# A change to a kernel

A Trainium2 kernel in raw Bass. Each change is traced through the code before it is run; then its result is given, and at the end why.

## The inputs

From the reference program:

~~~python
kernel_name = 'mk_flamingo_gated_d4_seqx_r4_3e9163'
~~~

The reference program's inputs, by name, type and shape:

~~~text
x: float32 [4, 512, 256]
ctx_1024: float32 [4, 64, 256]
mask_BxSxS2_bk1: bool [4, 512, 64]
mask_BxS_ik1: int32 [4, 512]
g_xattn: float32 [4]
g_ffn: float32 [4]
L0_xattn_Wq: float32 [256, 1024]
L0_xattn_Wk: float32 [256, 1024]
L0_xattn_Wv: float32 [256, 1024]
L0_xattn_Wo: float32 [1024, 256]
L0_xattn_bo: float32 [256]
L0_ffn_clip_x: float32 [1]
L0_ffn_clip_down: float32 [1]
L0_ffn_w_gate: float32 [704, 256]
L0_ffn_w_up: float32 [704, 256]
L0_ffn_w_down: float32 [256, 704]
L1_xattn_Wq: float32 [256, 256]
L1_xattn_bq: float32 [256]
L1_xattn_Wk: float32 [256, 256]
L1_xattn_bk: float32 [256]
L1_xattn_Wv: float32 [256, 256]
L1_xattn_bv: float32 [256]
L1_ffn_gate_w: float32 [8, 256]
L1_ffn_lb_bias: float32 [8]
L1_ffn_w1: float32 [8, 256, 256]
L1_ffn_w2: float32 [8, 256, 256]
L1_ffn_cfc: float32 [256, 256]
L1_ffn_cproj: float32 [256, 256]
L2_xattn_Wq: float32 [256, 256]
L2_xattn_bq: float32 [256]
L2_xattn_Wk: float32 [256, 256]
L2_xattn_bk: float32 [256]
L2_xattn_Wv: float32 [256, 256]
L2_xattn_bv: float32 [256]
L2_xattn_Wfc: float32 [256, 256]
L2_xattn_bfc: float32 [256]
L2_ffn_w_gate: float32 [256, 8]
L2_ffn_w_expert: float32 [256, 256]
L2_ffn_b_expert: float32 [256]
L3_xattn_ln_l_w: float32 [256]
L3_xattn_ln_l_b: float32 [256]
L3_xattn_ln_c_w: float32 [256]
L3_xattn_ln_c_b: float32 [256]
L3_xattn_Wq: float32 [256, 1024]
L3_xattn_Wkv: float32 [256, 2048]
L3_xattn_Wo: float32 [1024, 256]
L3_xattn_bo: float32 [256]
L3_ffn_router_w: float32 [256, 8]
L3_ffn_w1: float32 [8, 256, 256]
L3_ffn_w2: float32 [8, 256, 256]
L3_ffn_shared_gate_up: float32 [256, 512]
L3_ffn_shared_down: float32 [256, 256]
L3_ffn_shared_gate_w: float32 [256, 1]
~~~

## The kernel

This version passes the check below. Parts that the changes do not touch are left out, as marked.

~~~python
from contextlib import ExitStack
import numpy as np
import concourse.bass as bass
from concourse import mybir
ALU = mybir.AluOpType
ACT = mybir.ActivationFunctionType
AX = mybir.AxisListType
F32 = mybir.dt.float32
F32R = mybir.dt.float32r
BF16 = mybir.dt.bfloat16
U32 = mybir.dt.uint32
I32 = mybir.dt.int32
U8 = mybir.dt.uint8
I8 = mybir.dt.int8
P = 128
D = 256
KD = D // P
NB, S = 4, 512
TB = S // P
# ... lines 20 to 25 left out
FQ = 704
NFQ = (FQ + P - 1) // P
RFQ = FQ - (NFQ - 1) * P
# ... lines 29 to 43 left out
def start_of(pipe, stage):
    return sum(PRE[pipe][s] + NB * PER[pipe][s] for s in range(stage))
def wq_fills(stage):
    return start_of("pt", stage) + (2 if stage == 0 else 0)
class Block:
    def __init__(self, u, i=None):
        self.u, self.i = u, i
    def scaled(self, k, plus=0):
        return self.u * k + plus if self.i is None else self.i * (2 * k) + (self.u * k + plus)
    def fill(self, pipe, stage, k=0):
        first = start_of(pipe, stage) + PRE[pipe][stage] + k
        return self.scaled(PER[pipe][stage], first), (first + self.u * PER[pipe][stage]) % 2
def layers_kernel(nc, I, out):
    ctx = ExitStack()
    with ctx:
# ... lines 59 to 67 left out
        work = sb("work", [P, 4096])
        with nc.sbuf_tensor("xnT", [P, 2, KD, S], F32) as xnT, nc.sbuf_tensor("area1", [P, 16384], F32) as area1, nc.sbuf_tensor("area2", [P, 12288], F32) as area2, \
                nc.sbuf_tensor("area3", [P, 9216], F32) as area3:
            pass
        xlo = sb("xlo", [P, 2, KD, S], F32R)
# ... lines 73 to 75 left out
        xnTR = sb("xnTR", [P, 2, 2, KD * S], F32R)
# ... lines 77 to 79 left out
        hidR = sb("hidR", [P, 2, 2, 2 * S], F32R)
# ... lines 81 to 83 left out
        ident = sb("ident", [P, P])
        identb = sb("identb", [P, P], BF16)
        ones = sb("ones", [P, P])
# ... lines 87 to 122 left out
        th = sb("th", [P, TB, NE + 1])
# ... lines 124 to 127 left out
        qs = sb("qs", [P, 16])
        qw = sb("qw", [P, 4, NFQ])
# ... lines 130 to 139 left out
        hmax = sb("hmax", [P, NB * NFQ])
        pt = [ctx.enter_context(nc.psum_tensor(f"pt{i}", [P, 512], F32)) for i in range(2)]
        sh = [ctx.enter_context(nc.psum_tensor(f"sh{i}", [P, 1024], F32)) for i in range(2)]
        ob = [ctx.enter_context(nc.psum_tensor(f"ob{i}", [P, 512], F32)) for i in range(2)]
        gu = [(sh[0][:, 0:512], sh[0][:, 512:1024]), (sh[1][:, 0:512], sh[1][:, 512:1024]),
              (ob[0][:, :], ob[1][:, :]), (pt[0][:, :], pt[1][:, :])]
        xin = work[:, 0:2 * D]
        prob = [work[:, i * 1024:(i + 1) * 1024] for i in range(2)]
        probT = work[:, 2048:3072]
        prob1 = [work[:, i % 2 * 1024 + i // 2 * TB * C:i % 2 * 1024 + (i // 2 + 1) * TB * C] for i in range(NB)]
        mx1, sm1, rsm1 = ([a[:, 0, i * TB:(i + 1) * TB] for i in range(NB)] for a in (mx, sm, rsm))
        BY_POOL, BY_DVE = (1, 4), (0, 2, 3, 5)
        gate_t = [work[:, i * S:(i + 1) * S] for i in range(4)]
        hq = [work[:, i * 2048:i * 2048 + NFQ * S // 2].bitcast(BF16) for i in range(2)]
# ... lines 154 to 160 left out
        kT16 = work[:, 0:2048]
        vD16 = area2[:, 8192:12288].rearrange("p (m b j c) -> p m b j c", m=MI, b=NB, j=2)
        wqT16 = work[:, 2048:4096]
        xn_all = area1[:, 0:4096]
        hall = area1[:, 4096:16384].rearrange("p (f t) -> p f t", f=NFQ)
        qnat = area3[:, 0:NFQ * D * 2 + KD * FQ]
        qint = area3[:, 4608:6912].bitcast(BF16)
        wgT = area3[:, 0:NFQ * P].bitcast(BF16).rearrange("p (k f) -> p k f", k=KD)
        wuT = area3[:, NFQ * P:2 * NFQ * P].bitcast(BF16).rearrange("p (k f) -> p k f", k=KD)
        wdT = area3[:, 2 * NFQ * P:3 * NFQ * P].bitcast(BF16).rearrange("p (f d) -> p f d", f=NFQ)
        sdb = area3[:, 2304:2560]
        xqT = area3[:, 6912:8960].bitcast(BF16).rearrange("p (k t) -> p k t", k=KD)
        xqi = work[:, 0:2048].bitcast(BF16)
        x8 = area1[:, 0:1024].bitcast(I8)
        back_y = work[:, :].rearrange("p (i c) -> p i c", i=2)[:, :, 1536:2048]
        h8 = [area3[:, 2560 + i * 768:3328 + i * 768].bitcast(I8) for i in range(2)]
        w1h = [area2[:, 8192 + i * 512:8704 + i * 512] for i in range(7)]
        class Fold:
            def __init__(self, kT, wT, bq, A, cb, V, Vt=None):
                self.kT, self.wT, self.bq, self.A, self.cb, self.V, self.Vt = kT, wT, bq, A, cb, V, Vt
        xn_done = area1[:, 0:4096]
        fold2 = Fold(kT=xn_done[:, 0:512], wT=[xn_done[:, 512:1024]], bq=xn_done[:, 1024:1280],
                     A=area3[:, 8192:8704], cb=area3[:, 8704:8960], V=area2[:, 8192:9216])
        fold4 = Fold(wT=[xn_done[:, 1280 + i * 512:1792 + i * 512] for i in range(3)], kT=xn_done[:, 2816:3328],
# ... lines 185 to 206 left out
        sorted_x = work[:, 0:8 * ROW].rearrange("p (i q c) -> p i q c", i=4, q=2)
        hpair = [work[:, 2064 + i * 512:2576 + i * 512] for i in range(2)]
        wide = [work[:, 3088 + i * 320:3408 + i * 320].rearrange("p (j e) -> p j e", e=NE) for i in range(2)]
        ej, valid, dump, rowi, woff, back_to = (work[:, 3728 + i * NJ:3728 + (i + 1) * NJ] for i in range(6))
        rowi, woff, back_to = rowi.bitcast(I32), woff.bitcast(I32), back_to.bitcast(U32)
        back_row = work[:, 3968:4048].rearrange("p (r j) -> p r j", r=2)
        per_e = work[:, 4048:4080].rearrange("p (r e) -> p r e", r=4)
        upto = wide[1][:, NE:2 * NE, :]
        sgw = work[:, 4080:4096]
        ypair = [xn[:, i % 2 * 512:(i % 2 + 1) * 512] for i in range(NPAIR - 2)] + [work[:, i * 512:(i + 1) * 512] for i in range(2)]
# ... lines 217 to 222 left out
        for u, (_, tiles) in last_sums.items():
# ... lines 224 to 252 left out
        pt_full, pt_moved = sem("pt_full"), sem("pt_moved")
# ... lines 254 to 263 left out
        act_done = {1: sem("act_done1")}
# ... lines 265 to 273 left out
        def moe_rings(name, n):
            return {s: [sem(f"{name}{s}_{i}") for i in range(n)] for s in (3, 7)}
# ... lines 276 to 287 left out
        q_inv, q_int, q_diag = map(sem, "q_inv q_int q_diag".split())
        q_amax, q_top, q_scaled = map(sem, "q_amax q_top q_scaled".split())
        x_clip, h_clip, x_int, hq_ready = map(sem, "x_clip h_clip x_int hq_ready".split())
        gu_full, gu_half = map(sem, "gu_full gu_half".split())
        gu_out, gu_mul, hall_zero = map(sem, "gu_out gu_mul hall_zero".split())
        bias_made = sem("bias_made")
        def xt(b, j):
            return x[:, bass.ds(b.scaled(TB * D, j * D), D)]
        def T1_fill(stage, k):
            return start_of("pt", stage) if k == 0 else straight[k - 1].fill("pt", stage, 1)[0]
        fill7, ahead, behind = {}, {}, {}
        def fills67():
            def at(where, t, *names):
                where[t] = where.get(t, ()) + names
            for u in range(NB - 1):
                at(ahead, 4 * u + 1, ("norm6", u + 1, 0), ("norm6", u + 1, 1))
                at(behind, 4 * u + 6, ("norm7", u, 0), ("norm7", u, 1))
# ... lines 305 to 308 left out
            for t in range(NT):
                for name in ahead.get(t, ()) + (("prob", t, 0), ("prob", t, 1)) + behind.get(t, ()):
# ... lines 311 to 317 left out
        def fills23():
            n = Block(NB - 1).fill("pt", 2)[0]
# ... lines 320 to 326 left out
        def fill1(stage, u, k):
            if stage == 2 and u == NB - 1:
                return fill3[(("exps",), ("moved", 0), ("moved", 1), ("weight", 0), ("weight", 1), ("weight", 2), ("weight", 3))[k]]
            return Block(u).fill("pt", stage, k)[0]
# ... lines 331 to 333 left out
        def score_fill(stage, u, j):
            if stage == 0 and u == 0 and j < 2:
                return SCORES0 + j, j
            return Block(u).fill("sh", stage, j)
        def prob_fill(stage, t, half):
            if stage == 6:
                return fill7["prob", t, half]
            b, j = t // TB, t % TB
            return Block(b).fill("pt", stage, half + 2 * j + (2 if j == 3 and b < 2 else 0) + (2 if b < 3 else 0))[0]
        def T0_fill(u):
            return 8 if u == 1 else Block(u - 2).fill("pt", 0, 8)[0]
        def x6_par(u):
            return ln7["norm6", u] % 2 if u < 3 else ln7["norm6", 1] % 2
        ln7 = {name: start_of("ln", 6) + i for i, name in enumerate(
# ... lines 348 to 357 stand in the diff
                sp.dma_start(dst, src).then_inc(s, 16)
            def load_columns(dst, src, s):
                sp.dma_start(dst, src, allow_slow_non_contiguous=True).then_inc(s, 16)
            def rows(w, k=KD):
                return w.rearrange("(k p) n -> p k n", p=P)
            def as3(a, k=KD):
                return a.rearrange("p (k n) -> p k n", k=k)
# ... lines 365 to 391 left out
            for w, n in ((0, "L0_ffn_w_gate"), (1, "L0_ffn_w_up")):
                a = qnat[:, w * NFQ * D:(w + 1) * NFQ * D].rearrange("p (c n) -> p c n", c=NFQ)
                load(a[:, 0:NFQ - 1, :], rows(I[n][0:(NFQ - 1) * P, :]), in_n)
                load(a[0:RFQ, NFQ - 1, :], I[n][(NFQ - 1) * P:FQ, :], in_n)
            load(as3(qnat[:, 2 * NFQ * D:2 * NFQ * D + KD * FQ]), rows(I["L0_ffn_w_down"]), in_n)
# ... lines 397 to 407 left out
            def moe(stage):
# ... lines 409 to 411 left out
                for i in range(NPAIR):
                    if i % 4 == 0:
                        _, row = nc.values_load_multi_w_load_instructions(
# ... lines 415 to 424 left out
                    for q in range(2):
                        sp.dma_start(sorted_x[:, i % 4, q, :], xg_rows[bass.ds(row[2 * (i % 4) + q], P), :]).then_inc(
# ... lines 427 to 429 left out
                for b in range(NB):
                    for h in range(2):
                        sp.dma_start(y_of[b][:, h * 1024:(h + 1) * 1024].rearrange("p (t c) -> p t c", t=TB // 2),
                                     yt[(2 * b + h) * S:(2 * b + h + 1) * S, :].rearrange("(t p w) d -> p t (w d)", p=P, w=2)).then_inc(
# ... lines 434 to 455 left out
        def _(pool):
# ... lines 457 to 463 left out
            ones_where(ident[:, :], ALU.not_equal, [[-1, P]], 1, 1.0, 0.0)
# ... lines 465 to 467 left out
            pool.memset(ones[:, :], 1.0).then_inc(const_made, 1)
# ... lines 469 to 507 left out
            def to_int(a, o, inv):
# ... lines 509 to 512 left out
                pool.tensor_scalar(o, a, MAGIC, None, ALU.subtract).then_inc(q_int, 1)
            for c in range(2 * NFQ + KD):
                if c in (2, 8):
                    split_x(2 if c == 2 else 3)
                if c < 2 * NFQ:
                    r = RFQ if c % NFQ == NFQ - 1 else P
                    to_int(qnat[0:r, c * D:(c + 1) * D], qint[0:r, c * D:(c + 1) * D],
                           qw[0:r, 1 + 2 * (c // NFQ), c % NFQ:c % NFQ + 1])
                else:
                    k, o = c - 2 * NFQ, 2 * NFQ * D + (c - 2 * NFQ) * FQ
                    to_int(qnat[:, o:o + FQ], qint[:, o:o + FQ], qd[:, 1, k:k + 1])
            for b in range(NB):
                block_rstd(NB + b, b)
            pool.wait_ge(o_full, start_of("o", 1))
# ... lines 527 to 536 stand in the diff
                pool.tensor_tensor(o, a, hi.bitcast(F32), ALU.subtract).then_inc(given, 1)
            def send(stage, b):
                pool.wait_ge(placed[stage], b + 1)
                for j in range(TB):
                    for w in range(2):
                        pool.indirect_dma_start(
                            xg_rows[:, :], bass.IndirectOffsetOnAxis(ap=dest[:, b % 2, 2 * j + w:2 * j + w + 1], axis=0),
                            xn_rows(stage, b)[:, j, :], None).then_inc(sent[stage][b % 2], 16)
            def give_back(stage):
                for i in range(NPAIR):
                    pool.wait_ge(idx_ready[stage], i + 1)
                    pool.wait_ge(y_moved[stage], i + 1)
                    for q in range(2):
                        pool.indirect_dma_start(
                            yt[:, :], bass.IndirectOffsetOnAxis(ap=back_to[:, 2 * i + q:2 * i + q + 1], axis=0),
# ... lines 552 to 625 left out
        def _(pe):
# ... lines 627 to 635 left out
            def transposes(n, slot, pieces, idn=None, cast=None, waited=False):
                if not waited:
                    pt_slot(n)
                for (r, c0, c1), src in pieces:
                    dst = pt[slot][:, :] if cast is None else pt[slot][:, :].bitcast(cast)
                    mm = pe.transpose(dst[0:r, c0:c1], src, (idn or ident)[0:src.shape[0], 0:src.shape[0]])
# ... lines 642 to 648 left out
            def first_norm_T(n0, count):
                pe.wait_ge(ln_done, count)
# ... lines 651 to 656 left out
                return xnT[:, (b.fill("ln", stage)[1] + 1) % 2]
            def wait_T(stage, u, k):
                if u == 0:
                    return
                pe.wait_ge(pt_moved, Block(u - 1).fill("pt", stage, k)[0] + 1)
            def T0(u):
                pe.wait_ge(ln_done, u + 1)
# ... lines 664 to 669 stand in the diff
                return mm
            def halves(n):
                pe.wait_ge(sh_half, HALVES(n))
            def scores16(stage, u, j):
                n, slot = score_fill(stage, u, j)
                sh_slot(n)
                if stage == 0 and u == 0:
                    halves(n - 2)
                if stage == 0 and u >= 1:
# ... lines 679 to 681 left out
                    for c in range(2):
# ... lines 683 to 685 left out
                        mm = product(sh[slot][:, c * 512:(c + 1) * 512], lhs, rhs)
# ... lines 687 to 690 left out
                if stage == 6 and u >= 1:
# ... lines 692 to 694 left out
                    for c in range(2):
                        q = slice(c * 512, (c + 1) * 512)
                        r = slice(u * 1024 + c * 512, u * 1024 + (c + 1) * 512)
                        mm = product(sh[slot][:, q], [m for k in range(KD) for m in (hi[:, k, t], hi[:, k, t], lo[:, k, t])],
# ... lines 699 to 701 left out
                for c in range(2):
                    mm = product(sh[slot][:, c * 512:(c + 1) * 512],
                                 [T(stage, Block(u))[:, k, j * P:(j + 1) * P] for k in range(KD)],
# ... lines 705 to 709 left out
            def fold16(stage, cT_, in_k, in_v, in_q, in_o, loads):
# ... lines 711 to 713 left out
                for w, given in ((wk16, in_k), (wv16, in_v)):
                    pe.wait_ge(given, loads)
                    for half in range(2):
# ... lines 717 to 719 left out
                        for q in range(4):
                            m = 4 * half + q
                            mm = product(sh[n % 2][:, q * NC_:(q + 1) * NC_],
# ... lines 723 to 766 left out
            def attend16(stage):
                def route(names):
                    for name in names:
# ... lines 770 to 777 left out
                        else:
                            counts(7, Block(name[1]), fill7[name])
# ... lines 780 to 786 left out
                for b in straight:
                    for j in range(TB):
# ... lines 789 to 804 left out
                        if stage == 6:
                            route(behind.get(t, ()))
# ... lines 807 to 812 left out
                        product(ob[slot][:, 0:D], [probT[:, m * P:(m + 1) * P] for m in range(MI)],
                                [valsO[:, (m * NB + b.u) * D:(m * NB + b.u + 1) * D] for m in range(MI)]
                                ).then_inc(o_full, 1)
            def fold_units(first, last):
                for u in range(first, min(last, KEYS6)):
# ... lines 818 to 829 left out
                    if u < 4 or 8 <= u < 12:
                        w = wk16 if u < 4 else wv6
                        for q in range(2):
                            m = 2 * (u % 4) + q
                            mm = product(o[:, q * NC_:(q + 1) * NC_],
                                         [w[:, k * INNER + m * P:k * INNER + (m + 1) * P] for k in range(KD)],
                                         [ctxnT[:, k, :] for k in range(KD)])
                    elif u < 8:
                        for q in range(4):
                            at = (q % 2) * INNER + (2 * (u - 4) + q // 2) * P
                            mm = pe.transpose(o[:, q * P:(q + 1) * P], wq16[:, at:at + P], ident[:, :])
# ... lines 841 to 846 left out
                for u in range(max(first, KEYS6), last, 2):
# ... lines 848 to 988 left out
            def logits7(u):
# ... lines 990 to 992 left out
                for j in range(TB):
                    mm = product(pt[n % 2][:, j * width:(j + 1) * width],
# ... lines 995 to 997 left out
            def counts(stage, b, n):
                slot = n % 2
                pe.wait_ge(hot_ready[stage], b.scaled(1, 1))
# ... lines 1001 to 1010 left out
            def moe(stage, r, width):
                w_up, w_back = (wA, wB) if stage == 3 else (wB, wA)
                def shared_up(b, parts=range(PER["sh"][stage])):
                    xT = [T(stage, Block(shared_order[stage][b.u]))[:, k, :] for k in range(KD)]
                    for f in parts:
                        n, slot = b.fill("sh", stage, f)
                        sh_slot(n)
                        for g in range(2):
# ... lines 1019 to 1022 left out
                            mm = product(sh[slot][:, g * S:(g + 1) * S], lhs, xT)
                        mm.then_inc(sh_full, 1)
                def shared_back(b):
                    w = cprojT if stage == 3 else down
                    pe.wait_ge(sh_taken, b.fill("sh", stage, PER["sh"][stage] - 1)[0] + 1)
                    for pair in range(2):
                        n, slot = b.fill("o", stage, pair)
                        o_slot(n)
                        for q in range(2):
                            j = 2 * pair + q
                            mm = product(ob[slot][:, q * D:(q + 1) * D],
                                         [shid[b.u % 2][:, f * S + j * P:f * S + (j + 1) * P] for f in range(2)],
# ... lines 1035 to 1064 left out
                def x_T(i):
# ... lines 1066 to 1068 left out
                    for q in range(2):
                        for k in range(KD):
                            mm = pe.transpose(pt[i % 2][:, (2 * q + k) * P:(2 * q + k + 1) * P],
                                              sorted_x[:, i % 4, q, k * P:(k + 1) * P], ident[:, :])
                    mm.then_inc(xT_full[stage], 1)
                def three(o, lhs, w, off, n):
                    for k in range(2):
                        for t, (a, b) in enumerate(((0, 0), (0, 1), (1, 0))):
                            mm = pe.matmul(o, lhs[:, a, k * P:(k + 1) * P], w[:, b, bass.ds(off + k * D, D)],
# ... lines 1078 to 1087 left out
                def h_T(i):
# ... lines 1089 to 1091 left out
                    for q in range(2):
                        for k in range(2):
                            mm = pe.transpose(sh[1][:, (i % 2) * 512 + (2 * q + k) * P:(i % 2) * 512 + (2 * q + k + 1) * P],
                                              hpair[i % 2][:, q * D + k * P:q * D + (k + 1) * P], ident[:, :])
# ... lines 1096 to 1151 left out
            pe.wait_ge(q_int, 14)
            for w in range(2):
                for k in range(KD):
                    transposes(n, n % 2,
                               [((P, c * P, c * P + (RFQ if c == NFQ - 1 else P)),
                                 qint[0:(RFQ if c == NFQ - 1 else P), (w * NFQ + c) * D + k * P:(w * NFQ + c) * D + (k + 1) * P])
# ... lines 1158 to 1160 left out
            for cs in (range(0, 4), range(4, NFQ)):
                transposes(n, n % 2,
                           [((RFQ if c == NFQ - 1 else P, (c - cs[0]) * D + h * P, (c - cs[0]) * D + (h + 1) * P),
                             qint[:, o + h * FQ + c * P:o + h * FQ + min((c + 1) * P, FQ)])
# ... lines 1165 to 1167 left out
            pe.wait_ge(q_diag, 1)
            for h in range(KD):
                mm = pe.matmul(pt[n % 2][:, h * P:(h + 1) * P], ones[:, :], xn[:, h * P:(h + 1) * P], start=True, stop=True)
            mm.then_inc(pt_full, 1)
            n += 1
            def largest(k):
                pe.wait_ge(q_amax, k + 1)
# ... lines 1175 to 1201 stand in the diff
            w4 = (w1h[3], *fold4.wT)
            def back(b):
                pe.wait_ge(hq_ready, b.u + 1)
                for pair in range(2):
                    n, slot = b.fill("o", 1, pair)
                    o_slot(n)
                    for q in range(2):
                        j = 2 * pair + q
                        for f in range(NFQ):
                            r = RFQ if f == NFQ - 1 else P
                            mm = pe.matmul(ob[slot][:, q * D:(q + 1) * D],
                                           hq[b.u % 2][0:r, f * S + j * P:f * S + (j + 1) * P],
                                           wdT[0:r, f, :], start=(f == 0), stop=(f == NFQ - 1))
                    mm.then_inc(o_full, 1)
            pe.wait_ge(gu_half, 4 + NB * len(BY_DVE) - 2)
            fold1(2, 0, *w2)
            pe.wait_ge(gu_half, 4 + NB * len(BY_DVE))
            pe.wait_ge(gu_out, 2 + NB * len(BY_POOL))
# ... lines 1220 to 1241 left out
            for b in straight:
                router(5, b, 1, NE, 2)
                for pair in range(2):
                    n, slot = b.fill("o", 5, pair)
                    o_slot(n)
                    for q in range(2):
                        j = 2 * pair + q
                        mm = product(ob[slot][:, q * D:(q + 1) * D],
# ... lines 1250 to 1260 left out
            for u, (o, tiles) in last_sums.items():
                pe.wait_ge(y_in[2 * u + 1], 32)
                pe.wait_ge(o_added, straight[EARLY if u < NB - 1 else NB - 1].fill("o", 7, 1)[0] + 1)
                for q, j in enumerate(tiles):
                    mm = product(o[:, q * D:(q + 1) * D], [scale_mats[u, j, 0], scale_mats[u, j, 1], ident[:, :]],
# ... lines 1266 to 1268 left out
        def _(act):
# ... lines 1270 to 1288 left out
            def exps0(i, first, last):
                act.wait_ge(shifted[0], 2 * i + (2 if last > H // 2 else 1))
                for h in range(first, last):
                    p = prob[i % 2][:, h * C:(h + 1) * C]
                    a = act.activation(p, p, ACT.Exp, bias=mx[:, i % 2, h:h + 1], accum_out=sm[:, i % 2, h:h + 1])
                if last == H:
                    a.then_inc(exped[0], 1)
            def fold16(stage):
                n0 = start_of("sh", stage)
                p0 = wq_fills(stage)
                for e in range(4):
                    act.wait_ge(sh_full, n0 + e + 1)
                    src = sh[(n0 + e) % 2][:, 0:512]
                    if e < 2:
                        act.activation(kT16[:, e * 1024:e * 1024 + 512], src, ACT.Copy, scale=DH ** -0.5).then_inc(sh_half, 1)
# ... lines 1304 to 1320 left out
                act.copy(qs[:, 14:16], clips[:, :]).then_inc(gates_ready, 1)
# ... lines 1322 to 1346 left out
            def attend6():
                def exps(i):
                    act.wait_ge(sh_taken, Block(i // TB).fill("sh", 6, i % TB)[0] + 1)
# ... lines 1350 to 1365 left out
                for b in straight:
                    for j in range(TB):
# ... lines 1368 to 1386 left out
                        if i == 6:
                            act.wait_ge(sh_full, Block(1).fill("sh", 6, 3)[0] + 1)
# ... lines 1389 to 1395 left out
            def route_moves(names):
                for name in names:
# ... lines 1398 to 1405 left out
                    elif name[0] == "logits":
# ... lines 1407 to 1411 left out
                        act.activation(th[:, :, NE:NE + 1], src[:, :, NE:NE + 1], ACT.Tanh, scale=0.5).then_inc(pt_moved, 1)
# ... lines 1413 to 1428 left out
            def fold_moves(first, last):
                for u in range(first, last):
# ... lines 1431 to 1436 left out
                    if u < 4:
                        a = act.activation(kT6[:, u * 512:(u + 1) * 512], src, ACT.Copy, scale=DH ** -0.5)
# ... lines 1439 to 1457 left out
            def attend1(stage):
# ... lines 1459 to 1478 left out
                for b in straight:
                    n = fill1(stage, b.u, 0)
                    move(n, n % 2, probT[0:C, (b.u % 2) * S:(b.u % 2) * S + S], r=C)
# ... lines 1482 to 1499 left out
            def logits_move3(u):
# ... lines 1501 to 1506 left out
                act.activation(th[:, :, 0:NE], src, ACT.Tanh, scale=0.5).then_inc(pt_moved, 1)
# ... lines 1508 to 1514 left out
            def moe(stage, width):
                def shared_act(b, parts=range(PER["sh"][stage])):
                    for f in parts:
# ... lines 1518 to 1523 left out
                        else:
                            if b.u == 0:
                                act.activation(hpair[f], sh[slot][:, 0:S], ACT.Tanh, scale=0.5).then_inc(gate_act, 1)
                            else:
                                act.activation(hpair[f], sh[slot][:, 0:S], ACT.Silu).then_inc(gate_act, 1)
# ... lines 1529 to 1548 left out
                for i in range(NPAIR + 3):
# ... lines 1550 to 1554 left out
                    if 1 <= i < NPAIR + 1:
# ... lines 1556 to 1562 left out
                        else:
                            act.activation(hpair[m % 2], u, ACT.Silu).then_inc(h_ready[7], 1)
# ... lines 1565 to 1592 left out
            for w, wT in ((0, wgT), (1, wuT)):
                for k in range(KD):
                    move(n, n % 2, wT[:, k, 0:FQ], cols_=FQ, cast=BF16)
# ... lines 1596 to 1600 left out
            act.copy(wdT[0:RFQ, 5, :], pt[n % 2][:, :].bitcast(BF16)[0:RFQ, D:2 * D]).then_inc(pt_moved, 1)
            n += 1
            move(n, n % 2, sdb, cols_=D)
            n += 1
            def x_integers(b):
                act.wait_ge(x_clip, b + 1)
                if b >= 2:
                    act.wait_ge(pt_full, n + b - 1)
                act.copy(xqi[:, (b % 2) * 1024:(b % 2) * 1024 + 1024],
# ... lines 1610 to 1625 stand in the diff
                    slot = (b.u * NFQ + f) % 4
                    r = RFQ if f == NFQ - 1 else P
                    act.wait_ge(gu_full, b.scaled(NFQ, f + 1))
                    if (f - 4) % NFQ in BY_POOL:
                        act.wait_ge(gu_mul, b.scaled(2, BY_POOL.index((f - 4) % NFQ) + 1 + (0 if f < 4 else 2)))
# ... lines 1631 to 1639 stand in the diff
                if b >= 2:
                    act.wait_ge(o_full, straight[b - 2].fill("o", 1, 1)[0] + 1)
                act.copy(hq[b % 2], h8[b % 2]).then_inc(hq_ready, 1)
            def fold1(stage, part):
                m = start_of("sh", 1) + PRE["sh"][1] - 6 + (0 if stage == 2 else 3) + part
                F = folds[stage]
                bk = cols[:, 2:4] if stage == 2 else cols[:, 6:8]
# ... lines 1647 to 1657 left out
                else:
                    act.activation(F.A, src[:, 0:512], ACT.Copy, scale=-D ** -0.5)
                    a = act.activation(F.cb, src[:, 512:512 + NC_], ACT.Copy, scale=-D ** -0.5)
# ... lines 1661 to 1663 left out
            move(n, n % 2, fold2.wT[0])
# ... lines 1665 to 1668 left out
            for q in range(3):
                move(n + 1 + q, (n + 1 + q) % 2, fold4.wT[q])
# ... lines 1671 to 1692 left out
            for (u, j, w), mat in scale_mats.items():
                a = act.activation(mat, ident[:, :], ACT.Copy, scale=wK[:, u * TB + j, w:w + 1])
# ... lines 1695 to 1700 left out
        def _(dve):
            def tiles_of(b, t, k):
                return bass.ds(b.scaled(TB * k, t * k), k)
            def norm_stats(b, tile=None, tiles=TB, signal=None):
# ... lines 1705 to 1711 left out
                n = bass.ds(b.scaled(TB), tiles)
# ... lines 1713 to 1721 left out
            class Wrapped:
                def __init__(self, b):
                    self.b = b
                def scaled(self, k, plus=0):
                    if self.b.i is None or self.b.u == 0:
                        return Block((self.b.u + 1) % NB, self.b.i).scaled(k, plus)
                    return self.b.i * (-2 * k) + (2 * k + plus)
            def norm_next(stage, b, free):
                nxt = Wrapped(b)
                dve.wait_ge(ln_rstd, b.scaled(1, stage * NB + 2))
# ... lines 1732 to 1734 left out
            def xn_free(stage, b, k):
# ... lines 1736 to 1738 left out
                return b.scaled(per, start_of("pt", stage) + PRE["pt"][stage] - per + k + 1)
# ... lines 1740 to 1796 left out
            def extremes(b, first=0, end=TB):
                xb = x[:, (b.u * TB + first) * D:(b.u * TB + end) * D].rearrange("p (t d) -> p t d", t=end - first)
                for k, op in enumerate((ALU.max, ALU.min)):
                    dve.tensor_reduce(xmm[:, k, b.u * TB + first:b.u * TB + end], xb, AX.X, op)
            def shift0(i):
                n, slot = score_fill(0, i // TB, i % TB)
                for c in range(2):
# ... lines 1804 to 1811 left out
                    dve.tensor_reduce(mx[:, i % 2, c * H // 2:(c + 1) * H // 2], heads(p), AX.X, ALU.max,
# ... lines 1813 to 1924 left out
            def attend1(stage):
                def shift(b):
# ... lines 1927 to 1937 left out
                    dve.tensor_reduce(mx1[b.u], p, AX.X, ALU.min).then_inc(shifted[stage], 1)
# ... lines 1939 to 2123 left out
            def moe(stage):
                gate = gates[:, 5:6] if stage == 3 else gates[:, 7:8]
                def shared_hidden(b):
                    for f in range(2):
# ... lines 2128 to 2133 left out
                        dve.tensor_tensor(shid[b.u % 2][:, f * S:(f + 1) * S], sh[slot][:, S:2 * S], r,
                                          ALU.mult).then_inc(sh_taken, 1)
                def table():
                    count1, count, nblk, end = (per_e[:, i, :] for i in range(4))
# ... lines 2138 to 2146 left out
                    dve.tensor_scalar(count, count1, 1.0, None, ALU.add)
# ... lines 2148 to 2155 left out
                    dve.tensor_reduce(end, tmp[:, 0:NE, :], AX.X, ALU.add)
# ... lines 2157 to 2159 left out
                    dve.tensor_reduce(ej[:, :], ge, AX.X, ALU.add)
                    dve.tensor_tensor(tmp, ge, by_e(nblk), ALU.mult)
                    dve.drain()
                    dve.tensor_reduce(first, tmp, AX.X, ALU.add)
# ... lines 2164 to 2174 left out
                    dve.tensor_tensor(ge, ge, by_e(count), ALU.mult)
                    dve.drain()
                    dve.tensor_reduce(first, ge, AX.X, ALU.add)
# ... lines 2178 to 2183 left out
                def shared_sums(b):
                    of = Block(shared_order[stage][b.u])
# ... lines 2186 to 2188 left out
                def low_parts(first, last):
                    for g in range(first, last):
# ... lines 2191 to 2260 left out
            norm_stats(Block(0), lambda j: xin[:, j * D:(j + 1) * D], 2, c_var)
            dve.wait_ge(c_rstd, 1)
            apply_norm(xn_tile, lambda j: xin[:, j * D:(j + 1) * D], Block(0), 2).then_inc(c_done, 1)
# ... lines 2264 to 2270 left out
            def row_max(w):
                if w == 0:
                    dve.wait_ge(in_late, 16 * NLATE)
                    dve.wait_ge(in_n, 16 * 5)
                    dve.memset(qw[:, :, :], 1.0)
                    dve.drain()
                if w < 2:
                    a = qnat[:, w * NFQ * D:(w + 1) * NFQ * D].rearrange("p (c n) -> p c n", c=NFQ)
                    dve.tensor_reduce(qw[:, 2 * w, 0:NFQ - 1], a[:, 0:NFQ - 1, :], AX.X, ALU.max, apply_absolute_value=True)
                    dve.tensor_reduce(qw[0:RFQ, 2 * w, NFQ - 1:NFQ], a[0:RFQ, NFQ - 1, :], AX.X, ALU.max,
                                      apply_absolute_value=True)
                else:
                    dve.tensor_reduce(qd[:, 0, :], qnat[:, 2 * NFQ * D:2 * NFQ * D + KD * FQ].rearrange("p (k n) -> p k n", k=KD),
                                      AX.X, ALU.max, apply_absolute_value=True)
            def weight_scales():
                dve.drain()
                for a in (qw[:, 0, :], qw[:, 2, :], qd[:, 0, :]):
                    dve.tensor_scalar(a, a, 1.0 / QMAX, None, ALU.mult)
                dve.drain()
                for w in range(2):
                    dve.reciprocal(qw[:, 2 * w + 1, :], qw[:, 2 * w, :])
# ... lines 2292 to 2310 left out
            dve.tensor_reduce(qs[:, 0:1], xmm[:, :, :].rearrange("p k t -> p (k t)"), AX.X, ALU.max,
                              apply_absolute_value=True).then_inc(q_amax, 1)
            def scale_of(k):
                dve.wait_ge(q_top, k + 1)
                dve.tensor_reduce(qs[:, 2 + k:3 + k], ob[0][:, 0:P], AX.X, ALU.max)
                dve.tensor_scalar(qs[:, 8 + k:9 + k], qs[:, 14 + k:15 + k], 0.5, 0.5, ALU.mult, ALU.add)
                dve.drain()
                dve.tensor_tensor(qs[:, 8 + k:9 + k], qs[:, 8 + k:9 + k], qs[:, 2 + k:3 + k], ALU.mult)
                dve.drain()
                dve.tensor_scalar(qs[:, 4 + k:5 + k], qs[:, 8 + k:9 + k], 1.0 / QMAX, None, ALU.mult)
# ... lines 2321 to 2330 stand in the diff
                n = start_of("pt", 1) + 5 + b
                dve.wait_ge(pt_full, n + 1)
                dve.wait_ge(pt_moved, n)
# ... lines 2334 to 2368 stand in the diff
            fold_bias(4)
            scale_of(1)
            def quantise(b):
                if b >= 2:
                    dve.wait_ge(hq_ready, b - 1)
                dve.tensor_scalar(h8[b % 2].rearrange("p (f t) -> p f t", f=NFQ), hall[:, :, b * S:(b + 1) * S], qs[:, 7:8], None,
                                  ALU.mult).then_inc(h_clip, 1)
# ... lines 2376 to 2387 left out
            dve.tensor_scalar(sdb, sdb, qs[:, 5:6], gates[:, 4:5], ALU.mult, ALU.mult).then_inc(q_scaled, 1)
# ... lines 2389 to 2407 left out
            def route5(b):
# ... lines 2409 to 2413 left out
                softmax_probs(b.scaled(1, 1))
                dve.tensor_reduce(sr[:, 3, :], ws[:, :, :], AX.X, ALU.max)
# ... lines 2416 to 2422 left out
                dve.tensor_reduce(sr[:, 0, :], c3, AX.X, ALU.add)
# ... lines 2424 to 2446 left out
def kernel(**inputs):
# ... lines 2448 to 2457 left out
    out = nc.dram_tensor("out_0", (NB, S, D), F32, kind="ExternalOutput").ap()
# ... lines 2459 to 2461 left out
~~~

## The check

Each version is built for the chip and then run in the instruction-level simulator with its race detector on. The run must end, and the outputs must be finite and agree with the reference within bounds. A version can fail by a data race, a semaphore race, a deadlock, NaN or inf, wrong values, a read of memory that it has not written, or a refusal by the build. The simulator fills memory that was never written with NaN and refuses most reads of bytes that still belong to an earlier tile. The race detector takes semaphore waits and drains, with what follows from them, as order. Queue order serves between TensorE's matmuls and transposes, except in the row-tile case below; on another engine it does not order a compute instruction's write after an earlier compute instruction's read, whatever the distance. It also counts as data races, when nothing orders them, two engines on one PSUM bank and 32-partition quadrant, reads included; two matmuls from different row tiles of one tiling mode into one bank and quadrant; and two Pool instructions in which different Q7 cores both read or both write the same 16 partitions, the cores being counted from each operand's start partition. A wait on an engine's compute instruction covers its earlier compute instructions. Most reads of SBUF or PSUM bytes last written under another tensor's name are refused, padding included.

## Change 1, to the kernel above

~~~diff
--- before.py
+++ after.py
@@ -348,10 +348,6 @@
             (("norm6", 1), ("norm6", 2), ("norm7", 0), ("norm6", 3), ("norm7", 1), ("norm7", 2), ("norm7", 3)))}
         block = ctx.enter_context(nc.Block())
         straight = [Block(u) for u in range(NB)]
-        def blocks_of(eng, body):
-            with eng.Fori(0, NB // 2) as i:
-                for u in range(2):
-                    body(Block(u, i))
         @block.sync
         def _(sp):
             def load(dst, src, s):
@@ -527,10 +523,11 @@
             pool.memset(hall[:, NFQ - 1, :], 0.0).then_inc(hall_zero, 1)
             def gate_times_up(b):
                 for r, f in enumerate(BY_POOL):
-                    h = hall[:, f, bass.ds(b.scaled(S), S)]
+                    h = hall[:, f, b.u * S:(b.u + 1) * S]
                     pool.wait_ge(gu_out, b.scaled(2, 2 + r + 1))
                     pool.tensor_tensor(h, h, gate_t[(b.u * NFQ + f) % 4], ALU.mult).then_inc(gu_mul, 1)
-            blocks_of(pool, gate_times_up)
+            for b in straight:
+                gate_times_up(b)
             for b in range(NB):
                 block_rstd(2 * NB + b, b)
             def rest(o, a, hi, given):
@@ -664,6 +661,9 @@
                 for k in range(KD):
                     n = T0_fill(u) + k
                     transposes(n, n % 2, [((P, j * P, (j + 1) * P), xn[:, j * D + k * P:j * D + (k + 1) * P]) for j in range(TB)])
+            def warm(o, count):
+                for _ in range(count):
+                    pe.matmul(o[:, 0:P], ident[:, :], ones[:, :], start=True, stop=True)
             def product(o, lhs, rhs):
                 for k, (a, b) in enumerate(zip(lhs, rhs)):
                     mm = pe.matmul(o, a, b, start=(k == 0), stop=(k == len(lhs) - 1))
@@ -1175,27 +1175,36 @@
                 pe.transpose(ob[0][:, 0:P], qs[:, k:k + 1].broadcast_to([P, P]), ident[:, :]).then_inc(q_top, 1)
             pe.wait_ge(o_added, start_of("o", 1))
             largest(0)
-            for b in range(NB):
+            warm(sh[1], 12)
+            first_turn = n
+            def turn(b):
+                n = first_turn + b
                 pe.wait_ge(x_int, b + 1)
                 transposes(n, n % 2, [((P, k * S + j * P, k * S + (j + 1) * P),
                                        xqi[:, (b % 2) * 1024 + j * D + k * P:(b % 2) * 1024 + j * D + (k + 1) * P])
                                       for k in range(KD) for j in range(TB)], identb, BF16)
-                n += 1
-            pe.wait_ge(pt_moved, n - 3)
-            def gate_up(b):
-                for f in range(NFQ):
-                    if b.u == 0 and f == 3:
-                        pe.wait_ge(pt_moved, n)
-                    last, behind = (f - 4) % NFQ, f < 4
-                    if last in BY_POOL:
-                        pe.wait_ge(gu_out, b.scaled(2, BY_POOL.index(last) + 1 + (0 if behind else 2)))
-                    else:
-                        pe.wait_ge(gu_half, b.scaled(4, BY_DVE.index(last) + 1 + (0 if behind else 4)))
-                    for w, wT in ((0, wgT), (1, wuT)):
-                        mm = product(gu[(b.u * NFQ + f) % 4][w], [wT[:, k, f * P:(f + 1) * P] for k in range(KD)],
-                                     [xqT[:, k, bass.ds(b.scaled(S), S)] for k in range(KD)])
-                    mm.then_inc(gu_full, 1)
-            blocks_of(pe, gate_up)
+            def gate_up(b, f):
+                last, behind = (f - 4) % NFQ, f < 4
+                if last in BY_POOL:
+                    pe.wait_ge(gu_out, b.scaled(2, BY_POOL.index(last) + 1 + (0 if behind else 2)))
+                else:
+                    pe.wait_ge(gu_half, b.scaled(4, BY_DVE.index(last) + 1 + (0 if behind else 4)))
+                for w, wT in ((0, wgT), (1, wuT)):
+                    mm = product(gu[(b.u * NFQ + f) % 4][w], [wT[:, k, f * P:(f + 1) * P] for k in range(KD)],
+                                 [xqT[:, k, b.u * S:(b.u + 1) * S] for k in range(KD)])
+                mm.then_inc(gu_full, 1)
+            n += NB
+            turn(0)
+            turn(1)
+            pe.wait_ge(pt_moved, first_turn + 1)
+            gate_up(straight[0], 0)
+            turn(2)
+            gate_up(straight[0], 1)
+            turn(3)
+            gate_up(straight[0], 2)
+            pe.wait_ge(pt_moved, first_turn + NB)
+            for u in range(3, NB * NFQ):
+                gate_up(straight[u // NFQ], u % NFQ)
             pe.wait_ge(in_c, 16 * 9)
             n2 = start_of("pt", 2) - 6
             w2 = (fold2.wT[0], w1h[1], w1h[2])
@@ -1610,16 +1619,14 @@
                          x8[:, b * TB * D:(b + 1) * TB * D]).then_inc(x_int, 1)
             def xq_move(b):
                 full(n + b)
-                if b > 0:
-                    act.wait_ge(pt_moved, n + b)
                 act.copy(xqT[:, :, b * S:(b + 1) * S],
                          pt[(n + b) % 2][:, :].bitcast(BF16).rearrange("p (k t) -> p k t", k=KD)).then_inc(pt_moved, 1)
+            act.activation(th[:, 0, 0:1], ones[:, 0:1], ACT.Silu)
             x_integers(0)
             x_integers(1)
             xq_move(0)
             x_integers(2)
             x_integers(3)
-            xq_move(2)
             act.wait_ge(q_scaled, 1)
             def gate_silu(b):
                 for f in range(NFQ):
@@ -1631,9 +1638,10 @@
                     act.activation(gate_t[slot][0:r, :], gu[slot][0][0:r, :], ACT.Silu,
                                    scale=qw[0:r, 0, f:f + 1]).then_inc(act_done[1], 1)
                     if f in BY_POOL:
-                        act.activation(hall[:, f, bass.ds(b.scaled(S), S)], gu[slot][1], ACT.Copy,
+                        act.activation(hall[:, f, b.u * S:(b.u + 1) * S], gu[slot][1], ACT.Copy,
                                        scale=qw[:, 2, f:f + 1]).then_inc(gu_out, 1)
-            blocks_of(act, gate_silu)
+            for b in straight:
+                gate_silu(b)
             n = start_of("pt", 2) - 6
             def h_integers(b):
                 act.wait_ge(h_clip, b + 1)
@@ -2321,10 +2329,18 @@
                 dve.drain()
                 dve.reciprocal(qs[:, 6 + k:7 + k], qs[:, 4 + k:5 + k])
                 dve.drain()
+            dve.memset(hmax[:, :], 0.0).then_inc(gu_out, 2)
+            dve.wait_ge(q_int, 14)
+            dve.memset(wgT[:, :, FQ:NFQ * P], 0.0).then_inc(gu_mul, 2)
+            dve.drain()
+            dve.memset(wuT[:, :, FQ:NFQ * P], 0.0).then_inc(gu_half, 4)
             scale_of(0)
             dve.tensor_scalar(rstd[:, :], rstd[:, :], qs[:, 6:7], None, ALU.mult)
             dve.drain()
             for b in range(NB):
+                if b == 2:
+                    dve.tensor_scalar(qw[:, 0, :], qw[:, 0, :], qs[:, 4:5], None, ALU.mult)
+                    dve.tensor_scalar(qw[:, 2, :], qw[:, 2, :], qs[:, 4:5], None, ALU.mult).then_inc(q_scaled, 1)
                 apply_norm(lambda j: x8[:, (b * TB + j) * D:(b * TB + j + 1) * D],
                            lambda j: x[:, (b * TB + j) * D:(b * TB + j + 1) * D], straight[b], TB).then_inc(x_clip, 1)
             def xq_move(b):
@@ -2334,35 +2350,28 @@
                 dve.tensor_copy(xqT[:, :, b * S:(b + 1) * S],
                                 pt[n % 2][:, :].bitcast(BF16).rearrange("p (k t) -> p k t", k=KD)).then_inc(pt_moved, 1)
             xq_move(1)
-            dve.tensor_scalar(qw[:, 0, :], qw[:, 0, :], qs[:, 4:5], None, ALU.mult)
-            dve.tensor_scalar(qw[:, 2, :], qw[:, 2, :], qs[:, 4:5], None, ALU.mult).then_inc(q_scaled, 1)
-            dve.memset(hmax[:, :], 0.0).then_inc(gu_out, 2)
-            dve.wait_ge(q_int, 14)
-            dve.memset(wgT[:, :, FQ:NFQ * P], 0.0).then_inc(gu_mul, 2)
-            dve.drain()
-            dve.memset(wuT[:, :, FQ:NFQ * P], 0.0).then_inc(gu_half, 4)
-            xq_move(3)
             dve.wait_ge(hall_zero, 1)
-            with dve.Fori(0, NB // 2) as i:
-                def magnitude(n):
-                    b, f = Block(n // NFQ, i), n % NFQ
-                    done = sum(g <= f + 1 for g in BY_DVE)
-                    dve.wait_ge(gu_half, b.scaled(4, 4 + done))
-                    if f in BY_POOL or f + 1 in BY_POOL:
-                        dve.wait_ge(gu_mul, b.scaled(2, 2 + sum(g <= f + 1 for g in BY_POOL)))
-                    dve.tensor_reduce(hmax[:, bass.ds(b.scaled(NFQ, f), 2)], hall[:, f:f + 2, bass.ds(b.scaled(S), S)], AX.X,
-                                      ALU.max, apply_absolute_value=True)
-                for n in range(2 * NFQ):
-                    b, f = Block(n // NFQ, i), n % NFQ
-                    r = RFQ if f == NFQ - 1 else P
-                    if f in BY_DVE:
-                        dve.wait_ge(act_done[1], b.scaled(NFQ, f + 1))
-                        dve.scalar_tensor_tensor(hall[0:r, f, bass.ds(b.scaled(S), S)], gu[n % 4][1][0:r, :],
-                                                 qw[0:r, 2, f:f + 1], gate_t[n % 4][0:r, :],
-                                                 ALU.mult, ALU.mult).then_inc(gu_half, 1)
-                    if n >= 2 and n % 2 == 0:
-                        magnitude(n - 2)
-                magnitude(2 * NFQ - 2)
+            def magnitude(n):
+                b, f = straight[n // NFQ], n % NFQ
+                done = sum(g <= f + 1 for g in BY_DVE)
+                dve.wait_ge(gu_half, b.scaled(4, 4 + done))
+                if f in BY_POOL or f + 1 in BY_POOL:
+                    dve.wait_ge(gu_mul, b.scaled(2, 2 + sum(g <= f + 1 for g in BY_POOL)))
+                dve.tensor_reduce(hmax[:, b.u * NFQ + f:b.u * NFQ + f + 2], hall[:, f:f + 2, b.u * S:(b.u + 1) * S], AX.X,
+                                  ALU.max, apply_absolute_value=True)
+            for n in range(NB * NFQ):
+                b, f = straight[n // NFQ], n % NFQ
+                r = RFQ if f == NFQ - 1 else P
+                if f in BY_DVE:
+                    dve.wait_ge(act_done[1], b.scaled(NFQ, f + 1))
+                    dve.scalar_tensor_tensor(hall[0:r, f, b.u * S:(b.u + 1) * S], gu[n % 4][1][0:r, :],
+                                             qw[0:r, 2, f:f + 1], gate_t[n % 4][0:r, :],
+                                             ALU.mult, ALU.mult).then_inc(gu_half, 1)
+                if n in (0, 1):
+                    xq_move(2 + n)
+                if n >= 2 and n % 2 == 0:
+                    magnitude(n - 2)
+            magnitude(NB * NFQ - 2)
             dve.drain()
             dve.tensor_reduce(qs[:, 1:2], hmax[:, :], AX.X, ALU.max).then_inc(q_amax, 1)
             fold_bias(2)
~~~

### Trace

1. The hunks in order.
   - Setup: `blocks_of` (a two-trip loop) goes.
   - Pool: `gate_times_up` runs over `straight` on `hall` and `gate_t`, with `gu_out` and `gu_mul`.
   - PE: new `warm`, reading `ident` and `ones`.
   - PE: 12 warm matmuls into `sh[1][:, 0:128]`. The four x transposes (`turn`) interleave with `gate_up` units 0 to 2, touching `xqi`, `pt`, `xqT` and `gu`.
   - ACT: a one-element Silu into `th`; `xq_move(2)` leaves ACT. `gate_silu` is unrolled.
   - DVE: the three memsets move before `scale_of(0)`, and the `qw` scaling moves inside the norm loop.
   - DVE: `xq_move(2)` and `xq_move(3)` sit inside the unrolled gate loop.

2. Unrolling. With `i` None, `scaled(k, plus)` is `u*k + plus`. Pool waits on `gu_out` for 3, 4 at b=0 and 9, 10 at b=3. The increments are 2 from the memset and 2 per block, so 10 in all. `gu_half` starts at 4 and gains 4 per block, so 20, which is the later `4 + NB * len(BY_DVE)`. For unit 0, `(0-4)%6` is 2 and the wait is `gu_half` 2; unit 1 wants 3, unit 2 wants `gu_out` 2, unit 3 wants `gu_half` 4. A middle trip, b=2 f=4: last is 0, and the wait is 8+1+4 = 13, which is block 2's f=0 result (4+8+1). The counts hold.

3. Warm matmuls. Can anyone still read `sh[1]`? PE has passed `pe.wait_ge(o_added, start_of("o", 1))`. The stage 0 score reads by DVE feed the probabilities behind those outputs, so they are ordered. ACT's earlier reads precede its weight moves, for which PE's pt fills wait. `ones` and `ident` already served the diagonal matmul and the transposes. Each matmul is its own start/stop group, and the Trainium skill says matmuls complete in program order, so unit 1's overwrite of `sh[1]` is in order. This closes.

4. DVE memsets. Does the earlier `dve.wait_ge(q_int, 14)` close a cycle? `scale_of(0)` waits for `q_top`, which PE raises in `largest(0)` after its own `pe.wait_ge(q_int, 14)`. The requirement already stood there, so no cycle. The `wgT` padding is bf16 columns 704:768, words 352:384 and 736:768 of `area3`, inside `qnat` (words 0:4480). Pool's reads of it end with `q_int` 14. ACT's moves write columns 0:704 only.

5. `gu_out` now reaches 2 before `scale_of(0)` reads `ob[0]`. Can unit 2 overwrite `ob[0]` too early? PE reaches unit 2 after `turn(3)`, whose `x_int` 4 follows `x_clip` 4, which DVE raises after `scale_of(0)` and its drains. Closed.

6. `q_scaled`. ACT waits for 1 before reading `qw`. DVE's own first read of `qw[:, 2]` follows `act_done[1]`, which follows `q_scaled`. `qs[:, 4:5]` is behind a drain. Closed.

7. The preload Silu. `ones` reaches ACT through PE's diagonal matmul and the `pt_full` of the `sdb` move. The printed writes of `th` come in later stages, and any user in omitted lines cannot be checked.

8. Deadlock in the new order, with F = `first_turn`. `turn(0)` and `turn(1)` need `x_int` 1 and 2. `pt_moved` F+1 comes from ACT's `xq_move(0)`. `x_integers(2)` and `(3)` need `pt_full` F+1 and F+2, both given by the first two turns. Unit 0 raises `gu_full` to 1, ACT gives `act_done` 1, and DVE finishes n=0 and enters `xq_move(2)`. `turn(2)` waits for a pt slot freed by move 0, `turn(3)` for one freed by DVE's move 1. Moves 2 and 3 take `pt_moved` to F+4, then unit 3 may overwrite `pt`. DVE's `dve.wait_ge(pt_moved, n)` chains the moves, so the counts have one meaning. No cycle.

9. Buffers of the interleaved turns. `xqi` is `work[:, 0:2048].bitcast(BF16)` and block b uses elements `(b % 2) * 1024` to +1024. In fp32 words, b=0 and b=2 occupy `work` 0:512, b=1 and b=3 occupy 512:1024. `gate_t[i]` is `work[:, i * S:(i + 1) * S]`, so `gate_t[0]` is words 0:512 and `gate_t[1]` is 512:1024. The two views alias exactly.

10. Can ACT write `gate_t[0]` while block 2's integers are still needed? PE's order is `turn(1)`, `gate_up(straight[0], 0)`, `turn(2)`. `turn(2)` reads `xqi[:, 0:1024]`, words 0:512. ACT, after `x_integers(3)` and `q_scaled`, runs f=0: slot 0, `act.wait_ge(gu_full, b.scaled(NFQ, f + 1))`, a wait for 1. `(0-4)%6` is 2, not in `BY_POOL`, so the `gu_mul` wait is skipped. The next line writes `gate_t[slot][0:r, :]`, all of words 0:512 on 128 partitions.

11. Does any wait cover `turn(2)`? `gu_full` 1 is raised by unit 0's last matmul, issued before `turn(2)`, so it says nothing of that turn. The last `pt_full` wait on ACT is `x_integers(3)`, which needs F+2, the fill of `turn(1)`. ACT's `xq_move(2)`, whose `full(n + b)` held ACT until `turn(2)` was complete, is the removed line. `q_scaled` is raised by DVE before the norm of block 2 and does not depend on PE's turn 2. Nothing orders the eight transposes' reads against the Silu write.

12. The same for block 3: `turn(3)` reads words 512:1024 after unit 1, while ACT's f=1 writes `gate_t[1]` after `gu_full` 2, which unit 1 raised. A second unordered pair. In the old code all four turns preceded unit 0 on PE, so `gu_full` 1 covered them.

13. Remaining places. `xqT` block 0 is covered for units 0 to 2 by `pt_moved` F+1, and later blocks by F+4. `magnitude(0)` waits for `gu_half` 5 and `gu_mul` 3, which are unit 0's and unit 1's results. `hmax` has its zeros from the moved memset, earlier than every reduce.

14. Weighing. Waits, counts and the `ob` and `pt` reuse hold. The missing order between `turn(2)`'s reads of `xqi` and ACT's write of `gate_t[0]` exists on every schedule, and the pair at block 3 follows it. Overwritten integers could also spoil values, but the race detector should report the unordered access first. The forecast is a data race on `work` words 0:512 between TensorE and ScalarE.

Verdict before the run: it fails with a data race (chance of passing: 4 in 100).

### Result

The version failed with a data race.

~~~text
RaceCondition: Single-core race (core 0)
WRITE(work) without proper synchronization with prior op READ(work) which is PE instruction #640, but this WRITE is only synchronized with PE instructions through #639.
Prior Instruction I-2519 :  PE Matmult wait:S[pt_moved]>=54 out=[dt.bfloat16@pt1_set:[[1024, 128], [1, 128]]] in=[dt.bfloat16@identb_set:[[128, 128], [1, 128]], dt.bfloat16@work_set:[[8192, 128], [1, 128]]] start_tensor_calc=True stop_tensor_calc=True is_transpose=True tile_size=(128, 128) tile_position=(0, 0) 
Current Instruction I-9187 : ACT Activation wait:S[gu_full]>=1 out=[dt.float32@work_set:[[4096, 128], [1, 512]]] in=[dt.float32@sh0_set:[[1024, 128], [1, 512]], 0, dt.float32@qw_set:[[24, 128], [1, 1]], 0] func=ActivationFunctionType.Silu  update:S[act_done1]++1
~~~

## Trying a fix

Steps 10 to 12 found this: I-2519 is `turn(2)`'s last transpose, PE #640, and I-9187 is the `gate_t[0]` Silu, whose `gu_full` 1 reaches only PE #639. ACT must wait for `turn(2)`'s `pt_full` before slot 0, and for `turn(3)`'s before slot 1.

~~~diff
--- before.py
+++ after.py
@@ -1634,4 +1634,6 @@
                     r = RFQ if f == NFQ - 1 else P
                     act.wait_ge(gu_full, b.scaled(NFQ, f + 1))
+                    if b.u == 0 and f < 2:
+                        act.wait_ge(pt_full, n + 3 + f)
                     if (f - 4) % NFQ in BY_POOL:
                         act.wait_ge(gu_mul, b.scaled(2, BY_POOL.index((f - 4) % NFQ) + 1 + (0 if f < 4 else 2)))
~~~

On ACT `n` is still `first_turn`, so the waits for `n + 3` and `n + 4` cover `turn(2)` and `turn(3)`. Those turns need `x_int`, already raised, and slots freed by moves 0 and 1, neither of which needs a Silu; no cycle appears. Slots 2 and 3 lie in `work` words 1024:2048, outside the integers. The remaining risk is a later fault, such as the preload write into `th` against an omitted user. Chance of passing: 86 in 100.

The patched version passed the check.

The run confirms that the two added waits order the Silu writes of both slots after the turns and bring no deadlock; the patched version was not run on a chip. It cures the fault. ACT can no longer write slot 0 before `turn(2)` is done, nor slot 1 before `turn(3)` is done; the interleaving on PE stays.

"`turn(2)`'s last transpose": I-2519 follows #639 directly and shows no update, so it is the first.

"ACT must wait": by the code, issuing both turns before unit 0 on PE would also serve, at the price of the interleaving; that order was not run.

## Why change 1 failed

The check's rule decides: a wait on an engine's compute instruction covers it and its earlier compute instructions, never later ones. Before the change all four turns preceded unit 0 on PE, so the unit's `gu_full` covered their reads. ACT's `xq_move(2)` stood before the gate loop too.

A chip is exposed too: the Trainium skill, on the page "Trainium Architecture — The Big Picture", calls unsynchronised concurrent access to one memory a real hazard, and the Silu could replace integers not yet transposed. No run on a chip is shown.

The trace in hindsight. The forecast was right, and steps 9 to 11 decided it. The message's `pt_moved` wait of 54 fits F+1, giving F = 53 and fill 55, slot 1, as `pt1` shows.

Step 12's second pair, `turn(3)` against `gate_t[1]`, is not named by the message; the patched version orders it as well. Step 3's account of who last read `sh[1]`, step 7's users of `th` and step 11's reading of `full(n + b)` rest on left-out lines. The patched version differs from the failing one only in the two waits on ACT, so its pass settles for the simulator, with those waits in place, the doubts over warm matmuls, memsets, preload and deadlock.

To carry over. When a producer's reads of a scratch area are moved behind the instruction whose semaphore releases another engine's writes, compare the word ranges of every view of that area and check that this semaphore, or another wait ahead of the write, covers the last read of the words that the write replaces.
